# A change to a kernel

A Trainium2 kernel in raw Bass. Each change is traced through the code before it is run; then its result is given, and at the end why.

## The inputs

The reference program's inputs, by name, type and shape:

~~~text
x: float32 [2, 1024, 256]
ctx_1024: float32 [2, 154, 256]
L0_xattn_Wq: float32 [256, 256]
L0_xattn_b_q: float32 [256]
L0_xattn_Wk: float32 [256, 256]
L0_xattn_b_k: float32 [256]
L0_xattn_Wv: float32 [256, 256]
L0_xattn_b_v: float32 [256]
L0_xattn_Wo: float32 [256, 256]
L0_xattn_b_o: float32 [256]
L0_ffn_fast_b: float32 [16, 16]
L0_ffn_w_fc: float32 [1024, 256]
L0_ffn_w_proj: float32 [256, 1024]
L0_ffn_u: float32 [1024, 16]
L0_ffn_v: float32 [16, 256]
L0_ffn_gate: float32 []
L1_xattn_wq_w: float32 [256, 256]
L1_xattn_wk_w: float32 [256, 256]
L1_xattn_wv_w: float32 [256, 256]
L1_xattn_dense_w: float32 [256, 256]
L1_xattn_wq_b: float32 [256]
L1_xattn_wk_b: float32 [256]
L1_xattn_wv_b: float32 [256]
L1_xattn_dense_b: float32 [256]
L1_ffn_w_queries: float32 [256, 256]
L1_ffn_keys: float32 [4, 128, 2, 32]
L1_ffn_down_embed: float32 [4096, 256]
L1_ffn_up_embed: float32 [4096, 256]
L1_ffn_w_gate: float32 [512, 256]
L1_ffn_w_up: float32 [512, 256]
L1_ffn_w_down: float32 [256, 512]
L2_xattn_Wq: float32 [256, 256]
L2_xattn_Wk: float32 [256, 256]
L2_xattn_Wv: float32 [256, 256]
L2_xattn_Wo: float32 [256, 256]
L2_ffn_gate_weight: float32 [8, 256]
L2_ffn_w_gate: float32 [8, 128, 256]
L2_ffn_w_up: float32 [8, 128, 256]
L2_ffn_w_down: float32 [8, 256, 128]
L2_ffn_ws_gate: float32 [256, 256]
L2_ffn_ws_up: float32 [256, 256]
L2_ffn_ws_down: float32 [256, 256]
L3_xattn_Wq: float32 [256, 256]
L3_xattn_bq: float32 [256]
L3_xattn_Wk: float32 [256, 256]
L3_xattn_bk: float32 [256]
L3_xattn_Wv: float32 [256, 256]
L3_xattn_bv: float32 [256]
L3_xattn_Wo: float32 [256, 256]
L3_xattn_bo: float32 [256]
L3_ffn_Wg: float32 [256, 8]
L3_ffn_We: float32 [8, 256, 256]
L3_ffn_be: float32 [8, 256]
~~~

## The kernel

This version passes the check below. Parts that the changes do not touch are left out, as marked.

~~~python
from contextlib import ExitStack
import concourse.bass as bass
import numpy as np
from concourse import mybir
FP, BF, U32 = mybir.dt.float32, mybir.dt.bfloat16, mybir.dt.uint32
ALU, ACT, AX = mybir.AluOpType, mybir.ActivationFunctionType, mybir.AxisListType
P = 128
STOP = None
B, T, D = 2, 1024, 256
S = 154
H, DH = 16, 16
KT = D // P
NCH, CH = 4, 512
TI = CH // P
SR = S - P
SP_ = 160
G4 = 4
EPS = 1e-5
HID0, RANK = 1024, 16
NKEY, TOPK, PH, NEXP1, INTER = 128, 8, 4, 4096, 512
E2, M2 = 8, 10
E3 = 8
U = SP_ // 16
EXT = T + SP_
TOPC = 6
RING, GRP = 20, 4
NG = PH * TOPK // GRP
Q_PARTS, K_PARTS = (0, 0, 0, 1, 1, 1, 2), (0, 1, 2, 0, 1, 2, 0)
NB = len(Q_PARTS)
MROW = NB * DH
SWAP = [lane ^ 1 for lane in range(32)]
MAX_UNITS = [(i, h, min(h + 6, H)) for i in range(TI) for h in range(0, H, 6)]
NU = len(MAX_UNITS)
STEPS = dict(kv=(2, 0, 2), attn1=(1, 3, 2, 0, 2, 1, 1), attn2=(1, 3, 2, 0, 2, 1, 1), ffn1=(1, 0, 0, 1, 0, 2, 2), ffn2=(2, (0, 1, 1, 0, 1, 2, 0, 1, 1, 0), 0, 3, 2))
TERN_ROWS = {1: range(0, 4), 2: range(4, 8), 3: range(8, 10)}
ATTN_PACK = dict(wq=KT * D, wk=KT * D, wv=KT * D, wo=KT * D, bq=2, bk=2, bv=D, bo=D)
CORR_PACK = ATTN_PACK
# ... lines 38 to 41 left out
CONST_PACK = dict(ident=P, mask8=8, padrow=1, iota8=8, selh=2 * 32, valid=SP_)
LATE_PACK = dict(iota=T, ctxr=KT * B * SP_)
ROPE_PACK = dict(cos=T, sin=T)
def columns(pack):
    at, out = 0, {}
    for name, n in pack.items():
        out[name] = slice(at, at + n)
        at += n
    return out, at
# ... lines 51 to 65 left out
def build(nc, io, stop=None):
# ... lines 67 to 69 left out
    def instance(n):
        return sum(p[0] == phases[n][0] for p in phases[:n])
    def next_front(n):
        f = sum(m <= n for m in fronts)
        if f >= len(fronts):
            return None
        m = fronts[f]
        kind, b, _ = phases[n]
        if phases[m][0] == "ffn3" and phases[m - 1][0] == "out3":
            return f if kind == "out3" and b == 1 else None
        return f if n == (fronts[f - 1] if f else 0) else None
    def is_tail(n):
        f = next_front(n)
        return f is not None and phases[fronts[f]][2] == phases[n][2]
    def stack_of(n):
        return n + 1 if n + 1 < len(phases) and phases[n + 1][0] == "attn" else None
    def stacks_before(f):
        return sum(phases[m][0] == "attn" for m in fronts[:f])
    ctx = ExitStack()
    with ctx:
        def sb(name, shape, dt=FP):
            return ctx.enter_context(nc.sbuf_tensor(name, shape, dt))
        def sem(name):
            return ctx.enter_context(nc.semaphore(name))
# ... lines 94 to 96 left out
        xt = sb("xt", [P, KT, CH])
# ... lines 98 to 100 left out
        AC, AN = columns(ATTN_PACK)
        CC, CN = columns(CORR_PACK)
# ... lines 103 to 105 left out
        F3, F3N = columns(FFN3_PACK)
        KC, KN = columns(CONST_PACK)
# ... lines 108 to 111 left out
        wf = sb("wf", [P, max(4096, F1N, F2N, F3N)])
# ... lines 113 to 120 left out
        psum = ctx.enter_context(nc.psum_tensor("psum", [P, 8, 512], FP))
        scrq = nc.dram_tensor("scr_queries", (3, D, CH), BF).ap()
        scrk = nc.dram_tensor("scr_keys", (3, D, B * SP_), BF).ap()
        scr1 = nc.dram_tensor("scr_corr", (4, P, T + 16), FP).ap()
        scr2 = nc.dram_tensor("scr_roll", (B, H, 2 * T), FP).ap()
        scrv = nc.dram_tensor("scr_v", (B, SP_, D), FP).ap()
        def bank(i):
            return psum[:, i, :]
# ... lines 129 to 134 left out
        def w(name, kt=KT, where=wattn, cols=AC):
            return where[:, cols[name]].rearrange("p (k n) -> p k n", k=kt)
        def keys(b):
            at = b * H * SP_ // 2
            return bufB[:, at:at + H * SP_ // 2].bitcast(BF).rearrange("p (h k) -> p h k", h=H)
        VA_AT = H * SP_
        QS_AT = VA_AT + 4 * 512
        QP_AT = QS_AT + H * CH // 2
        queries = bufB[:, QS_AT:QP_AT].bitcast(BF).rearrange("p (h n) -> p h n", h=H)
        qparts = bufB[:, QP_AT:QP_AT + 3 * CH].bitcast(BF).rearrange("p (z g n) -> p z g n", z=3, g=2)
        def vmain(b):
            return bufB[:, VA_AT + b * 512:VA_AT + (b + 1) * 512]
        def vrest(b):
            at = VA_AT + 1024 + b * 512
            return bufB[:, at:at + 512].rearrange("p (g n) -> p g n", g=G4)
# ... lines 150 to 154 left out
        fr_var, fr_std, fr_xn, fr_tp, fr_ev = (sem(s) for s in ("fr_var", "fr_std", "fr_xn", "fr_tp", "fr_ev"))
# ... lines 156 to 172 left out
        f3_lg, f3_ls, f3_ex, f3_gt, f3_gp, f3_gs, f3_b, f3_y, f3_x = (
            sem(s) for s in ("f3_lg", "f3_ls", "f3_ex", "f3_gt", "f3_gp", "f3_gs", "f3_b", "f3_y", "f3_x"))
# ... lines 175 to 183 left out
        def normed(f):
            kind, _, c = phases[fronts[f]]
            return xg[c % 3] if kind == "ffn1" else xa
        def enter(eng, me, n):
            if n:
                for e, s in ends.items():
                    if e != me:
                        eng.wait_ge(s, n)
        def leave(eng, me):
            eng.drain().then_inc(ends[me], 1)
        def after_phase(kind, layer):
            name = f"attn{layer or 1}" if kind == "attn" else kind
            return STEPS[name][-1] if name in STEPS else 0
        class Gather:
            def __init__(self):
                self.named = self.taken = 0
            def take(self, count):
                first = self.taken
                self.taken = min(self.named, first + count)
                return range(first, self.taken)
            def rest(self, c):
                return self.take(max(0, (c + 1) * TI * NG - self.taken))
        class Own:
            def __init__(self, eng, s):
                self.eng, self.s, self.n = eng, s, 0
            def mark(self, ins):
                self.n += 1
                ins.then_inc(self.s, 1)
            def wait(self):
                self.eng.wait_ge(self.s, self.n)
            def link(self, ins):
                self.mark(ins)
                self.wait()
        def A(at, n):
            return bufA[:, at:at + n]
# ... lines 219 to 242 left out
        def f0(name):
            return raw0[:, F0[name]]
        def w1(name, kt=KT):
            return w(name, kt, wf, F1)
# ... lines 247 to 264 left out
        def w2(name, kt=KT):
            return w(name, kt, wf, F2)
# ... lines 267 to 274 left out
        def w3(name, kt=KT):
            return w(name, kt, wf, F3)
# ... lines 277 to 285 left out
        gatet = A(512, 512)
# ... lines 287 to 297 left out
        def kst(b, g):
            return bufB[:, (2 * b + g) * U * P:(2 * b + g + 1) * U * P].rearrange("p (u n) -> p u n", u=U)
        def vst(b, g):
            at = 4 * U * P + (2 * b + g) * U * P
            return bufB[:, at:at + U * P].rearrange("p (u n) -> p u n", u=U)
        def roll(a):
            at = 2400 + a * (T + SP_) if a < 2 else (a - 2) * (T + SP_)
            return A(at, T + SP_)
        @block.tensor
        def _(eng):
            mm = eng.matmul
            def front(f):
                if f is None:
                    return
                eng.wait_ge(fr_xn, TI * (f + 1))
                if f:
                    eng.wait_ge(fr_ev, KT * f)
                if stacks_before(f):
                    eng.wait_ge(sk_p, stacks_before(f))
                for kt in range(KT):
                    for i in range(TI):
                        ins = eng.transpose(psum[:, 6 + kt, i * P:(i + 1) * P], normed(f)[:, i, kt * P:(kt + 1) * P], ident)
                    ins.then_inc(fr_tp, 1)
            def stack(n):
                if n is None:
                    return
                f = front_of[n]
                eng.wait_ge(fr_ev, KT * (f + 1))
                for g in range(2):
                    for kt in range(KT):
                        ins = mm(bank(6 + g), w("wq")[:, kt, g * P:(g + 1) * P], xt[:, kt, :], start=kt == 0, stop=kt == KT - 1)
                ins.then_inc(sk_q, 1)
            def kv(n, layer):
# ... lines 331 to 340 left out
                for b in range(B):
                    o = psum[:, 4 + b, 0:D]
                    for kt in range(KT):
                        mm(o, ctxt[:, kt, b * S:b * S + P], w("wv")[:, kt, :], start=kt == 0, stop=False)
                    mm(o, valid[:, 0:P], bias, start=False, stop=True)
                    for j in range(4):
                        o = psum[32 * j:32 * j + SR, 4 + b, D:2 * D]
                        for kt in range(KT):
                            mm(o, ctxt[:, kt, b * S + P:(b + 1) * S], w("wv")[:, kt, :], start=kt == 0, stop=False)
                        ins = mm(o, valid[:, 0:SR], bias, start=False, stop=True)
                ins.then_inc(kv_v, 1)
                if n == 0:
                    front(0)
                stack(stack_of(n))
            def attn(n, layer, c):
# ... lines 356 to 359 left out
                for u, (i, h0, h1) in enumerate(MAX_UNITS):
# ... lines 361 to 363 left out
                    for h in range(h0, h1):
                        z, at = (h - h0) // 3, (h - h0) % 3 * S
                        ins = mm(psum[:, pair + z, at:at + S], queries[0:MROW, h, i * P:(i + 1) * P], keys(b)[0:MROW, h, 0:S],
                                 start=True, stop=True)
                    ins.then_inc(at_p1, 1)
                eng.wait_ge(at_mx, NU * (k + 1))
# ... lines 370 to 374 left out
                def weigh(G):
                    eng.wait_ge(at_ex, 12 * k + 3 * G + 3)
                    if G:
                        eng.wait_ge(at_ou, 4 * k + G)
                    p = probs[G % 2]
                    mm(bank(5), vrest(b)[:, G, :], p[:, 4, :], start=True, stop=False, skip_group_check=True)
                    for j in range(4):
                        h = 4 * G + j
                        ins = mm(psum[32 * j:32 * j + 32, 5, :], vmain(b)[:, h * 32:h * 32 + 32], p[:, j, :],
                                 start=False, stop=True, skip_group_check=True)
                    ins.then_inc(at_pv, 1)
                for G in range(G4):
                    for a in range(2):
                        if G:
                            eng.wait_ge(at_ex, 12 * k + 3 * (G - 1) + a + 1)
                        for z in range(2):
                            ins = mm(bank(2 * a + z), keys(b)[0:MROW + 1, 4 * G + 2 * a + z, 0:P],
                                     queries[0:MROW + 1, 4 * G + 2 * a + z, :], start=True, stop=True)
                        ins.then_inc(at_s2, 1)
                    if G:
                        eng.wait_ge(at_ex, 12 * k + 3 * G)
                    for j in range(4):
                        ins = mm(psum[32 * j:32 * j + 32, 4, :], keys(b)[0:MROW + 1, 4 * G + j, P:SP_],
                                 queries[0:MROW + 1, 4 * G + j, :], start=True, stop=True, skip_group_check=True)
                    ins.then_inc(at_s2, 1)
                    if G:
                        weigh(G - 1)
                    if G == 0 and not is_tail(n):
                        front(next_front(n))
                    if G == 1:
                        stack(stack_of(n))
# ... lines 406 to 417 left out
                for i in range(TI):
# ... lines 419 to 421 left out
                    if layer == 1:
                        ins = mm(psum[:, i, 0:D], valid[:, 0:P], wattn[0:1, AC["bo"]], start=False, stop=True)
                    ins.then_inc(at_wo, 1)
                if is_tail(n):
                    front(next_front(n))
            def tern(n):
                enter(eng, "pe", n)
                eng.wait_ge(ld_f0, 16)
                eng.wait_ge(tn_w, 1)
                mm(psum[0:RANK, 0, 0:D], f0("fbt")[0:RANK, :], f0("v")[0:RANK, :], start=True, stop=True).then_inc(tn_z, 1)
                eng.wait_ge(tn_zs, 1)
                for m in range(8):
                    if m >= 2:
                        eng.wait_ge(tn_nat, m - 1)
                    mm(psum[:, 1 + m % 2, 0:D], utg[0:RANK, m * P:(m + 1) * P], lowv[0:RANK, :],
                       start=True, stop=True).then_inc(tn_u, 1)
                eng.wait_ge(tn_nat, 8)
                for t in range(8):
# ... lines 440 to 451 left out
            def ffn0(n, c):
# ... lines 453 to 455 left out
                for m in range(8):
# ... lines 457 to 460 left out
                    ins.then_inc(f0_h, 1)
                front(next_front(n))
                stack(stack_of(n))
                eng.wait_ge(f0_sq, 8 * k + 8)
# ... lines 465 to 470 left out
            def ffn1(n, c):
# ... lines 472 to 480 left out
                def similarities(i):
                    if i >= 2:
                        eng.wait_ge(f1_tk, 4 * k + i - 1)
                    for p in range(2):
                        ins = mm(bank(2 * (i % 2) + p), q1[:, p, i * P:(i + 1) * P], w1("keys")[:, p, :], start=True, stop=True)
                    ins.then_inc(f1_sim, 1)
                similarities(0)
                similarities(1)
                for m in range(4):
# ... lines 490 to 495 left out
                    if m < 2:
                        similarities(m + 2)
                front(next_front(n))
                stack(stack_of(n))
                eng.wait_ge(f1_tk, 4 * k + 4)
# ... lines 501 to 505 left out
            def ffn2(n, c):
# ... lines 507 to 513 left out
                                 start=kt == 0, stop=kt == KT - 1)
                ins.then_inc(f2_lg, 1)
                gu = w2("gu").rearrange("p k (m r n) -> p k m r n", m=M2, r=2)
                for m in range(M2):
                    if m >= 2:
                        eng.wait_ge(f2_hm, M2 * k + m - 1)
                    for r in range(2):
                        for kt in range(KT):
                            ins = mm(bank(2 * (m % 2) + r), gu[:, kt, m, r, :], x[:, kt, :], start=kt == 0, stop=kt == KT - 1)
                    ins.then_inc(f2_g, 1)
                front(next_front(n))
                stack(stack_of(n))
                eng.wait_ge(f2_hm, M2 * (k + 1))
                down = w2("down", M2)
                for y in range(TI * 9):
                    i, e = y // 9, y % 9
                    if y >= 5:
                        eng.wait_ge(f2_x, TI * 9 * k + y - 4)
                    ms = (8, 9) if e == 8 else (e,)
                    for m in ms:
                        ins = mm(psum[:, y % 5, 0:D], hm2[:, m, i * P:(i + 1) * P], down[:, m, :], start=m == ms[0], stop=m == ms[-1])
                    ins.then_inc(f2_y, 1)
            def ffn3(n, c):
                k, x = instance(n), xt
                enter(eng, "pe", n)
                eng.wait_ge(ld_f3, 16)
                eng.wait_ge(fr_ev, KT * (front_of[n] + 1))
                for i in range(TI):
                    for kt in range(KT):
                        ins = mm(psum[:, 5, i * E3:(i + 1) * E3], x[:, kt, i * P:(i + 1) * P], w3("gate")[:, kt, :],
                                 start=kt == 0, stop=kt == KT - 1)
                ins.then_inc(f3_lg, 1)
                for y in range(TI * 4):
                    i, e = y // 4, y % 4
                    if y >= 4:
                        eng.wait_ge(f3_x, TI * 4 * k + y - 3)
                    for kt in range(KT):
                        ins = mm(bank(y % 4), x[:, kt, i * P:(i + 1) * P], w3("we")[:, kt, e * 512:(e + 1) * 512],
                                 start=kt == 0, stop=kt == KT - 1)
                    ins.then_inc(f3_y, 1)
                    if y == 3:
                        eng.wait_ge(f3_gt, k + 1)
                        for t in range(TI):
                            ins = eng.transpose(psum[0:E3, 4, t * P:(t + 1) * P], gate3[:, t * E3:(t + 1) * E3], ident)
                        ins.then_inc(f3_gp, 1)
                front(next_front(n))
                eng.wait_ge(f3_gs, k + 1)
                for i in range(TI):
                    ins = mm(psum[:, 4 + i // 2, (i % 2) * D:(i % 2 + 1) * D], gatet[0:E3, i * P:(i + 1) * P],
                             wf[0:E3, F3["be"]], start=True, stop=True)
                ins.then_inc(f3_b, 1)
            def kv3(n):
                enter(eng, "pe", n)
                eng.wait_ge(ld_attn, 16 * 4)
                eng.wait_ge(ld_late, 16)
                for g in range(2):
                    for kt in range(KT):
                        ins = mm(psum[:, g, 0:B * S], w("wk", KT, wattn, CC)[:, kt, g * P:(g + 1) * P], ctxt[:, kt, :],
                                 start=kt == 0, stop=kt == KT - 1)
                ins.then_inc(k3_k, 1)
                for b in range(B):
                    for r, (a, z) in enumerate(((0, P), (P, SP_))):
                        o = psum[0:z - a, 2 + b, r * D:(r + 1) * D]
                        for kt in range(KT):
                            mm(o, ctxr[:, kt, b * SP_ + a:b * SP_ + z], w("wv", KT, wattn, CC)[:, kt, :], start=kt == 0, stop=False)
                        ins = mm(o, valid[:, a:z], wattn[0:1, CC["bv"]], start=False, stop=True)
                ins.then_inc(k3_v, 1)
            def q3(n, c):
                k, x = instance(n), xt
                enter(eng, "pe", n)
                eng.wait_ge(fr_ev, KT * (front_of[n] + 1))
                for g in range(2):
                    for kt in range(KT):
                        ins = mm(bank(g), w("wq", KT, wattn, CC)[:, kt, g * P:(g + 1) * P], x[:, kt, :], start=kt == 0, stop=kt == KT - 1)
                ins.then_inc(q3_q, 1)
                front(next_front(n))
            def top(b):
                eng.wait_ge(co_rd, 32 * (b + 1))
                for g in range(2):
                    for N in range(2):
                        ins = mm(psum[0:32, 6 + N, :], selh[:, g, :], c2[2 * b + g][:, N * 512:(N + 1) * 512], start=g == 0, stop=g == 1,
                                 skip_group_check=True)
                ins.then_inc(co_m, 1)
            def corr(n, b):
                enter(eng, "pe", n)
                if b:
                    top(b - 1)
                for g in range(2):
                    for N in range(2):
                        for u in range(U):
                            ins = mm(bank(2 * g + N), kst(b, g)[:, u, :], qx[:, g, 16 * u + N * 512:16 * u + N * 512 + 512],
                                     start=u == 0, stop=u == U - 1)
                    ins.then_inc(co_c, 1)
            def out3(n, b):
                enter(eng, "pe", n)
                eng.wait_ge(tp_rd, 32 * (b + 1))
                for g in range(2):
# ... lines 611 to 616 left out
                    if g == 0 and b < B - 1:
                        top(b + 1)
                front(next_front(n))
                eng.wait_ge(o3_s, 4 * b + 4)
                for i in range(8):
# ... lines 622 to 633 left out
        def _(eng):
            act = eng.activation
            own = Own(eng, own_act)
            def front(f):
                if f is None:
                    return
                for kt in range(KT):
                    eng.wait_ge(fr_tp, KT * f + kt + 1)
                    act(xt[:, kt, :], bank(6 + kt), ACT.Copy).then_inc(fr_ev, 1)
            def stack(n):
                if n is None or phases[n][1] == 2:
                    return
                eng.wait_ge(sk_q, instance(n) + 1)
                eng.wait_ge(kv_wr, 16 * (phases[n][1] + 1))
                for g in range(2):
                    act(qf[:, g, :], bank(6 + g), ACT.Identity, bias=bqs[:, g:g + 1], scale=0.25).then_inc(sk_f, 1)
                    act(qparts[:, 0, g, :], bank(6 + g), ACT.Identity, bias=bqs[:, g:g + 1], scale=0.25).then_inc(sk_f, 1)
            gather = Gather()
            def gather_steps(groups):
                for g in groups:
                    eng.wait_ge(f1_dot, g + 1)
                    if g >= 4:
                        eng.wait_ge(f1_acc, g - 3)
                    act(thalf[:, g % 4, :], dots[:, g % 4, :], ACT.Tanh, scale=0.5).then_inc(f1_th, 1)
            def deviation(f):
                if f is None:
                    return
                kind, layer, c = phases[fronts[f]]
                if (kind, layer) == ("attn", 2):
                    gather_steps(gather.rest(c))
                if kind == "ffn1" and c >= 3:
                    gather_steps(gather.rest(c - 3))
                eng.wait_ge(fr_var, f + 1)
                act(stdev[:, :], vare[:, :], ACT.Sqrt).then_inc(fr_std, 1)
            def kv(n, layer):
# ... lines 669 to 678 left out
                if n == 0:
                    front(0)
                stack(stack_of(n))
                gather_steps(gather.take(STEPS["kv"][1]))
            def attn(n, layer, c):
# ... lines 684 to 691 left out
                def unload(G):
                    eng.wait_ge(at_pv, 4 * k + G + 1)
                    act(oun[:, G, :], bank(5), ACT.Copy).then_inc(at_ou, 1)
                for G in range(G4):
# ... lines 696 to 705 left out
                    if G == 0:
                        if not is_tail(n):
                            front(next_front(n))
                        gather_steps(before[0:1])
                    if G == 1:
# ... lines 711 to 722 left out
                if is_tail(n):
                    deviation(next_front(n))
                    front(next_front(n))
                gather_steps(gather.take(STEPS[f"attn{layer or 1}"][5]))
            def tern(n):
# ... lines 728 to 739 left out
            def ffn0(n, c):
                k = instance(n)
                enter(eng, "act", n)
                deviation(next_front(n))
                for m in range(8):
                    eng.wait_ge(f0_h, 8 * k + m + 1)
                    act(hid0[:, m, :], bank(m % 4), ACT.Relu).then_inc(f0_r, 1)
                front(next_front(n))
                stack(stack_of(n))
            def ffn1(n, c):
# ... lines 750 to 761 left out
                gather_steps(gather.take(STEPS["ffn1"][2]))
                front(next_front(n))
                eng.wait_ge(f1_sc, k + 1)
                act(ex1[:, :], ex1[:, :], ACT.Exp).then_inc(f1_se, 1)
# ... lines 766 to 770 left out
            def ffn2(n, c):
# ... lines 772 to 784 left out
                deviation(next_front(n))
                front(next_front(n))
                gather_steps(gather.take(STEPS["ffn2"][3]))
                stack(stack_of(n))
                for _ in range(TI):
                    gather_steps(gather.take(STEPS["ffn2"][2]))
            def ffn3(n, c):
                k = instance(n)
                enter(eng, "act", n)
                deviation(next_front(n))
                eng.wait_ge(f3_ls, k + 1)
                act(ex3[:, :], ex3[:, :], ACT.Exp).then_inc(f3_ex, 1)
                eng.wait_ge(f3_gp, k + 1)
                act(gatet[0:E3, :], psum[0:E3, 4, :], ACT.Copy).then_inc(f3_gs, 1)
                front(next_front(n))
            def kv3(n):
                enter(eng, "act", n)
                eng.wait_ge(k3_k, 1)
                for g in range(2):
                    for b in range(B):
                        act(k3t[:, g, b * SP_:b * SP_ + S], psum[:, g, b * S:(b + 1) * S], ACT.Identity,
                            bias=wattn[:, CC["bk"].start + g:CC["bk"].start + g + 1]).then_inc(k3_kt, 1)
                eng.wait_ge(k3_v, 1)
                for b in range(B):
                    act(v3m[:, b, :], psum[:, 2 + b, 0:D], ACT.Copy).then_inc(k3_vs, 1)
                    act(v3r[0:32, b, :], psum[0:32, 2 + b, D:2 * D], ACT.Copy).then_inc(k3_vs, 1)
            def q3(n, c):
                k = instance(n)
                enter(eng, "act", n)
                deviation(next_front(n))
                eng.wait_ge(q3_q, k + 1)
                at = (c % 2) * CH
                for g in range(2):
                    bias = wattn[:, CC["bq"].start + g:CC["bq"].start + g + 1]
                    act(qx[:, g, at:at + CH], bank(g), ACT.Identity, bias=bias)
                    if c % 2 == 0:
                        act(qx[:, g, T:EXT], psum[:, g, 0:SP_], ACT.Identity, bias=bias)
                front(next_front(n))
            def top(b):
                eng.wait_ge(tp_n, b + 1)
                act(topw[0:H, 0:8], topw[0:H, 0:8], ACT.Exp).then_inc(tp_e, 1)
            def corr(n, b):
                enter(eng, "act", n)
                if b:
                    eng.wait_ge(co_wr, 32 * b)
                    top(b - 1)
                for g in range(2):
                    eng.wait_ge(co_c, 2 * b + g + 1)
                    act(c1[g][:, 0:T], psum[:, 2 * g:2 * g + 2, :].rearrange("p a n -> p (a n)"), ACT.Copy).then_inc(co_s, 1)
                    act(c1[g][:, T:T + 16], psum[:, 2 * g, 0:16], ACT.Copy).then_inc(co_s, 1)
            def out3(n, b):
                enter(eng, "act", n)
                deviation(next_front(n))
                for g in range(2):
                    for N in range(2):
                        eng.wait_ge(o3_o, 4 * b + 2 * g + N + 1)
                        act(ot3[:, g, N * 512:(N + 1) * 512], bank(2 * g + N), ACT.Copy).then_inc(o3_s, 1)
                    if g == 0 and b < B - 1:
                        top(b + 1)
                front(next_front(n))
# ... lines 845 to 851 left out
        def _(eng):
            own = Own(eng, own_dve)
            tt, ts, stt = eng.tensor_tensor, eng.tensor_scalar, eng.scalar_tensor_tensor
            def cast(ap, shape):
                return ap.broadcast_to(shape)
            gather, added = Gather(), []
            def dot(g, j):
                c, i = g // (TI * NG), g // NG % TI
                row = ring[:, GRP * (g % (RING // GRP)) + j, 0:D]
                return eng.tensor_tensor_reduce(row, xg[c % 3][:, i, :], row, 1.0, 0.0, ALU.mult, ALU.add, dots[:, g % 4, j:j + 1])
            def add_row(g, j):
                x = x_sb[:, g // NG, :]
                return stt(x, ring[:, GRP * (g % (RING // GRP)) + j, D:2 * D], ew[:, g % 4, j:j + 1], x, ALU.mult, ALU.add)
            def step(g, more):
# ... lines 866 to 868 left out
                if more:
                    dot(g + 1, 0)
                own.wait()
                own.mark(stt(ew[:, s, :], thalf[:, s, :], 1.0, ew[:, s, :], ALU.add, ALU.mult))
                if more:
                    dot(g + 1, 1)
                if g:
                    eng.wait_ge(f1_acc, g)
                own.wait()
                own.mark(add_row(g, 0))
                if more:
                    dot(g + 1, 2)
                own.wait()
                own.mark(add_row(g, 1))
                if more:
                    dot(g + 1, 3).then_inc(f1_dot, 1)
                own.wait()
                own.link(add_row(g, 2))
                add_row(g, 3).then_inc(f1_acc, 1)
                added.append(g)
            def gather_steps(groups):
                for g in groups:
                    eng.wait_ge(gathered[g % (RING // GRP)], 16 * GRP * (g // (RING // GRP) + 1))
                    if g > len(added):
                        step(g - 1, True)
                    else:
                        for j in range(GRP):
                            ins = dot(g, j)
                        ins.then_inc(f1_dot, 1)
            def gather_all(c):
                if c < 0:
                    return
                gather_steps(gather.rest(c))
                if len(added) < (c + 1) * TI * NG:
                    step(len(added), False)
                eng.wait_ge(f1_acc, (c + 1) * TI * NG)
            def front(f):
                if f is None:
                    return
                kind, layer, c = phases[fronts[f]]
                if (kind, layer) == ("attn", 2):
                    gather_all(c)
                if kind == "ffn1":
                    gather_all(c - 3)
                if f == 1:
                    eng.wait_ge(ld_x, 16)
                for i in range(TI):
                    own.mark(eng.bn_stats(stats[:, i, :], x_sb[:, c * TI + i, :]))
                own.wait()
                for i in range(TI):
                    own.mark(eng.bn_aggr(mv[:, i, :], stats[:, i, :]))
                own.wait()
                ts(vare[:, :], mv[:, :, 1], EPS, None, ALU.add).then_inc(fr_var, 1)
                eng.wait_ge(fr_std, f + 1)
                own.link(eng.reciprocal(rstd[:, :], stdev[:, :]))
                own.link(tt(newton[:, :], rstd[:, :], rstd[:, :], ALU.mult))
                own.link(stt(newton[:, :], newton[:, :], -0.5, vare[:, :], ALU.mult, ALU.mult))
                own.link(stt(rstd[:, :], newton[:, :], 1.5, rstd[:, :], ALU.add, ALU.mult))
                if f:
                    eng.wait_ge(fr_tp, KT * f)
                for i in range(TI):
                    ts(normed(f)[:, i, :], x_sb[:, c * TI + i, :], mv[:, i, 0:1], rstd[:, i:i + 1], ALU.subtract, ALU.mult)\
                        .then_inc(fr_xn, 1)
            def add_x(c, i, src):
                return tt(x_sb[:, c * TI + i, :], x_sb[:, c * TI + i, :], src, ALU.add)
            def split(src, parts):
                own.link(tt(src, src, parts[0], ALU.subtract))
                own.link(eng.tensor_copy(parts[1], src))
                return tt(parts[2], src, parts[1], ALU.subtract)
# ... lines 938 to 955 left out
            def kv(n, layer):
# ... lines 957 to 963 left out
                own.mark(eng.memset(kts[:, :, :, S:SP_], 0.0))
                own.wait()
                eng.sem_inc(kv_m, 1)
                gather_steps(gather.take(STEPS["kv"][0]))
                eng.wait_ge(kv_kt, 2 * (layer + 1))
                if layer == 2:
# ... lines 970 to 972 left out
                    for g in range(2):
                        own.mark(tt(kts[:, g, :, 0:S], kts[:, g, :, 0:S], cos, ALU.mult))
                        own.mark(tt(ksw[:, g, :, 0:S], ksw[:, g, :, 0:S], sin, ALU.mult))
                    own.wait()
                    own.link(tt(kts, kts, ksw, ALU.add))
                own.link(eng.tensor_copy(kparts[:, 0], kts))
# ... lines 979 to 990 left out
            def attn(n, layer, c):
                k = instance(n)
                enter(eng, "dve", n)
                for u, (i, h0, h1) in enumerate(MAX_UNITS):
# ... lines 995 to 999 left out
                    else:
                        own.mark(eng.reduce_max(m4[:, i, h0:h0 + 3], psum[:, pair, 0:3 * S].rearrange("p (b s) -> p b s", b=3), AX.X))
                        own.mark(eng.reduce_max(m4[:, i, h0 + 3:h1], psum[:, pair + 1, 0:(nh - 3) * S].rearrange("p (b s) -> p b s", b=nh - 3), AX.X))
                        own.wait()
                        eng.sem_inc(at_mx, 1)
                    if u == 5:
                        gather_steps(gather.take(STEPS[f"attn{layer or 1}"][0]))
                if not is_tail(n):
                    front(next_front(n))
                gather_steps(gather.take(STEPS[f"attn{layer or 1}"][1]))
                stack(stack_of(n))
# ... lines 1011 to 1026 left out
                for i in range(TI):
                    eng.wait_ge(at_wo, 4 * k + i + 1)
                    own.mark(add_x(c, i, psum[:, i, 0:D]))
                if is_tail(n):
                    own.wait()
                    front(next_front(n))
                gather_steps(gather.take(STEPS[f"attn{layer or 1}"][5]))
            def scales():
                eng.wait_ge(ld_f0, 16)
                own.mark(eng.tensor_reduce(absum[:, 0:8], fcnat, AX.X, ALU.add, apply_absolute_value=True))
                own.link(eng.tensor_reduce(absum[:, 8:10], projnat, AX.X, ALU.add, apply_absolute_value=True))
                own.mark(ts(sclip[:, 0:8], absum[:, 0:8], 1.0 / D, 1e-5, ALU.mult, ALU.max))
                own.link(ts(sclip[:, 8:10], absum[:, 8:10], 1.0 / HID0, 1e-5, ALU.mult, ALU.max))
                own.mark(ts(hi_th, sclip, 0.5, None, ALU.mult))
                own.link(ts(lo_th, sclip, -0.5, None, ALU.mult))
            def ternary(rows):
                for r in rows:
                    nat, n_ = (fcnat[:, r, :], D) if r < 8 else (projnat[:, r - 8, :], HID0)
                    own.mark(ts(tplus[:, 0:n_], nat, hi_th[:, r:r + 1], sclip[:, r:r + 1], ALU.is_gt, ALU.mult))
                    own.link(ts(tminus[:, 0:n_], nat, lo_th[:, r:r + 1], sclip[:, r:r + 1], ALU.is_lt, ALU.mult))
                    own.link(tt(nat, tplus[:, 0:n_], tminus[:, 0:n_], ALU.subtract))
            def tern(n):
                enter(eng, "dve", n)
                ts(utg[0:RANK, :], utg[0:RANK, :], f0("gate")[0:RANK, :], None, ALU.mult).then_inc(tn_w, 1)
                for r in range(8):
                    eng.wait_ge(tn_u, r + 1)
                    tt(fcnat[:, r, :], fcnat[:, r, :], psum[:, 1 + r % 2, 0:D], ALU.add).then_inc(tn_nat, 1)
            def ffn0(n, c):
                k = instance(n)
                enter(eng, "dve", n)
                front(next_front(n))
                for m in range(8):
                    eng.wait_ge(f0_r, 8 * k + m + 1)
                    tt(hid0[:, m, :], hid0[:, m, :], hid0[:, m, :], ALU.mult).then_inc(f0_sq, 1)
                stack(stack_of(n))
                for i in range(TI):
                    eng.wait_ge(f0_y, 4 * k + i + 1)
                    add_x(c, i, psum[:, 4 + i % 2, 0:D]).then_inc(f0_x, 1)
            def ffn1(n, c):
                k = instance(n)
                enter(eng, "dve", n)
                front(next_front(n))
                gather_steps(gather.take(STEPS["ffn1"][0]))
                for i in range(TI):
                    eng.wait_ge(f1_sim, 4 * k + i + 1)
                    for p in range(2):
                        for h in range(PH):
                            own.mark(eng.max(topv[:, p, i * PH + h, :], psum[:, 2 * (i % 2) + p, h * NKEY:(h + 1) * NKEY]))
                    own.wait()
                    for p in range(2):
                        for h in range(PH):
# ... lines 1078 to 1086 left out
                R = 16
                own.link(tt(sums, cast(topv[:, 0].unsqueeze(3), [P, R, 8, 8]), cast(topv[:, 1].unsqueeze(2), [P, R, 8, 8]), ALU.add))
                for r in range(R):
                    own.mark(eng.max(best[:, r, :], sums[:, r].rearrange("p i j -> p (i j)")))
                own.wait()
                ex = ex1.rearrange("p (r k) -> p r k", r=R)
                tt(ex, best, cast(best[:, :, 0:1], [P, R, 8]), ALU.subtract).then_inc(f1_sc, 1)
                for r in range(R):
                    own.mark(eng.max_index(pos[:, r * 8:r * 8 + 8], best[:, r, :], sums[:, r].rearrange("p i j -> p (i j)")))
                own.wait()
                stack(stack_of(n))
                gather_steps(gather.take(STEPS["ffn1"][3]))
                own.mark(ts(pside[0], pos, 3, None, ALU.logical_shift_right))
                own.link(ts(pside[1], pos, 7, None, ALU.bitwise_and))
                for z in range(2):
                    own.mark(eng.tensor_copy(psidef[z], pside[z]))
                own.wait()
                for z in range(2):
                    own.mark(tt(eq[z].rearrange("p r k j -> p (r k) j"), cast(psidef[z].unsqueeze(2), [P, P, 8]),
                                cast(iota8.unsqueeze(1), [P, P, 8]), ALU.is_equal))
                own.wait()
                for z in range(2):
                    own.mark(tt(eq[z], eq[z], cast(topf[:, z].unsqueeze(2), [P, R, 8, 8]), ALU.mult))
                own.wait()
                for z in range(2):
                    own.mark(eng.reduce_sum(pick[z], eq[z].rearrange("p r k j -> p (r k) j"), AX.X))
                own.wait()
                own.link(stt(rowf, pick[0], float(NKEY), pick[1], ALU.mult, ALU.add))
                gather_steps(gather.take(STEPS["ffn1"][4]))
# ... lines 1116 to 1120 left out
                for i in range(TI):
                    eng.wait_ge(f1_y, 4 * k + i + 1)
                    own.mark(add_x(c, i, psum[:, i, 0:D]))
                own.wait()
                gather.named += TI * NG
                gather_steps(gather.take(STEPS["ffn1"][5]))
            def ffn2(n, c):
# ... lines 1128 to 1137 left out
                for m in range(M2):
                    eng.wait_ge(f2_sg, M2 * k + m + 1)
                    tt(hm2[:, m, :], sg2[:, m % 2, :], bank(2 * (m % 2) + 1), ALU.mult).then_inc(f2_hm, 1)
                    gather_steps(gather.take(STEPS["ffn2"][1][m]))
                front(next_front(n))
                gather_steps(gather.take(STEPS["ffn2"][3]))
                stack(stack_of(n))
                for y in range(TI * 9):
# ... lines 1146 to 1149 left out
                    src = psum[:, y % 5, 0:D]
                    ins = add_x(c, i, src) if e == 8 else stt(
                        x_sb[:, c * TI + i, :], src, comb2[0][:, i, e:e + 1], x_sb[:, c * TI + i, :], ALU.mult, ALU.add)
                    ins.then_inc(f2_x, 1)
                    if e == 8:
                        gather_steps(gather.take(STEPS["ffn2"][2]))
            def best_two(src, tv, ti, tf):
                for i in range(TI):
                    own.mark(eng.max(tv[:, i, :], src[:, i * 8:(i + 1) * 8]))
                own.wait()
                for i in range(TI):
                    own.mark(eng.max_index(ti[:, i, :], tv[:, i, :], src[:, i * 8:(i + 1) * 8]))
                own.wait()
                own.link(eng.tensor_copy(tf, ti))
            def spread(comb, tv, tf, scale):
                shape = [P, TI, 8]
                for r in range(2):
                    own.mark(tt(comb[r], cast(tf[:, :, r:r + 1], shape), cast(iota8.unsqueeze(1), shape), ALU.is_equal))
                own.wait()
                for r in range(2):
                    own.mark(tt(comb[r], comb[r], cast(tv[:, :, r:r + 1], shape), ALU.mult))
                own.wait()
                own.link(tt(comb[2], comb[0], comb[1], ALU.add))
                own.link(tt(comb[0], comb[2], cast(scale.unsqueeze(2), shape), ALU.mult))
            def ffn3(n, c):
                k = instance(n)
                enter(eng, "dve", n)
                front(next_front(n))
                eng.wait_ge(f3_lg, k + 1)
                lg = psum[:, 5, 0:TI * E3].rearrange("p (i e) -> p i e", i=TI)
                shape = [P, TI, E3]
                ex = ex3.rearrange("p (i e) -> p i e", i=TI)
                own.link(eng.reduce_max(mx3, lg, AX.X))
                tt(ex, lg, cast(mx3.unsqueeze(2), shape), ALU.subtract).then_inc(f3_ls, 1)
                eng.wait_ge(f3_ex, k + 1)
                own.link(eng.reduce_sum(s3[0], ex, AX.X))
                own.link(eng.reciprocal(s3[1], s3[0]))
                own.link(tt(pr3.rearrange("p (i e) -> p i e", i=TI), ex, cast(s3[1].unsqueeze(2), shape), ALU.mult))
                best_two(pr3, tv3, ti3, tf3)
                own.link(tt(s3[2], tv3[:, :, 0], tv3[:, :, 1], ALU.add))
                own.link(eng.reciprocal(s3[3], s3[2]))
                spread(comb3, tv3, tf3, s3[3])
                eng.sem_inc(f3_gt, 1)
                for y in range(TI * 4):
                    i, K = y // 4, TI * 4 * k + y
                    eng.wait_ge(f3_y, K + 1)
                    if y % 4:
                        eng.wait_ge(f3_x, K)
                    for r in range(2):
                        e = 2 * (y % 4) + r
                        ins = stt(x_sb[:, c * TI + i, :], psum[:, y % 4, r * D:(r + 1) * D], comb3[0][:, i, e:e + 1],
                                  x_sb[:, c * TI + i, :], ALU.mult, ALU.add)
                        if r == 0:
                            own.link(ins)
                    ins.then_inc(f3_x, 1)
                eng.wait_ge(f3_x, TI * 4 * (k + 1))
                eng.wait_ge(f3_b, k + 1)
                for i in range(TI):
                    add_x(c, i, psum[:, 4 + i // 2, (i % 2) * D:(i % 2 + 1) * D])
            def kv3(n):
                enter(eng, "dve", n)
                for g in range(2):
                    for b in range(B):
                        own.mark(eng.memset(k3t[:, g, b * SP_ + S:(b + 1) * SP_], 0.0))
                own.wait()
                eng.wait_ge(k3_kt, 4)
                shape = [P, U, 8, 16]
                mask = cast(mask8.unsqueeze(1).unsqueeze(3), shape)
                for b in range(B):
                    for g in range(2):
                        src = k3t[:, g, b * SP_:(b + 1) * SP_].rearrange("p (u s) -> p u s", u=U)
                        tt(kst(b, g).rearrange("p u (h s) -> p u h s", h=8), cast(src.unsqueeze(2), shape), mask, ALU.mult)
            def top(b):
                r = slice(0, H)
                eng.wait_ge(co_m, b + 1)
                if b:
                    eng.wait_ge(tp_wr, 32 * b)
                own.link(eng.tensor_copy(cor[r, :], psum[r, 6:8, :].rearrange("p a n -> p (a n)")))
                own.link(eng.max(topm[r, :], cor[r, :]))
                own.mark(eng.max_index(topj[r, :], topm[r, :], cor[r, :]))
                tt(topw[r, :], topm[r, :], cast(topm[r, 0:1], [H, 8]), ALU.subtract).then_inc(tp_n, 1)
                own.wait()
                own.link(eng.tensor_copy(topjf[r, :], topj[r, :]))
                own.link(ts(topjf[r, :], topjf[r, :], -1.0, float(T), ALU.mult, ALU.add))
                own.link(ts(topm[r, :], topjf[r, :], float(T), float(T), ALU.is_ge, ALU.mult))
                own.link(tt(topjf[r, :], topjf[r, :], topm[r, :], ALU.subtract))
                eng.wait_ge(tp_e, b + 1)
                own.link(eng.reduce_sum(rsum3[r, 0:1], topw[r, 0:TOPC], AX.X))
                own.link(eng.reciprocal(rsum3[r, 1:2], rsum3[r, 0:1]))
                own.link(ts(topw[r, :], topw[r, :], rsum3[r, 1:2], None, ALU.mult))
                for k in range(TOPC):
                    out = rollw if k == 0 else rollt[k % 2]
                    own.link(ts(out[r, :], iota[r, :], topjf[r, k:k + 1], topw[r, k:k + 1], ALU.is_equal, ALU.mult))
                    if k:
                        own.link(tt(rollw[r, :], rollw[r, :], out[r, :], ALU.add))
                eng.sem_inc(tp_r, 1)
            def out3(n, b):
                enter(eng, "dve", n)
                front(next_front(n))
                if b < B - 1:
                    top(b + 1)
                eng.wait_ge(o3_bo, b + 1)
                for i in range(8):
                    eng.wait_ge(o3_y, 8 * b + i + 1)
                    add_x(2 * b, i, psum[:, 4 + i % 2, 0:D]).then_inc(o3_x, 1)
            def q3(n):
                enter(eng, "dve", n)
                front(next_front(n))
            def corr(n, b):
                enter(eng, "dve", n)
                if b:
                    top(b - 1)
                else:
                    shape = [P, U, 8, 16]
                    mask = cast(mask8.unsqueeze(1).unsqueeze(3), shape)
                    eng.wait_ge(k3_rd, 16 * 32)
                    for b in range(B):
                        for g in range(2):
                            tt(vst(b, g).rearrange("p u (h d) -> p u h d", h=8), cast(v3s[:, 2 * b + g].unsqueeze(2), shape), mask, ALU.mult)
# ... lines 1269 to 1275 left out
        def _(eng):
            own = Own(eng, own_pool)
            for b in range(B):
                own.mark(eng.memset(vmain(b).rearrange("p (h n) -> p h n", h=H)[:, :, DH:32], 1.0))
                own.mark(eng.memset(vrest(b), 0.0))
            own.wait()
            for b in range(B):
                for j in range(4):
                    ins = eng.memset(vrest(b)[32 * j:32 * j + SR, :, j * 32 + DH:j * 32 + 32], 1.0)
            ins.then_inc(kv_z, 1)
            def add_bias(kind, layer, signal):
                for n, (kind_, layer_, c) in enumerate(phases):
                    if kind_ == kind and layer_ in layer:
                        enter(eng, "pool", n)
                        tiles = range(c * TI, (c + 1) * TI) if kind == "attn" else range(8 * layer_, 8 * layer_ + 8)
                        for t in tiles:
                            ins = eng.tensor_tensor(x_sb[:, t, :], x_sb[:, t, :], wattn[:, AC["bo"]], ALU.add)
                        ins.then_inc(signal, 1)
            add_bias("attn", (0,), at_bo)
            def fetch(g):
                c, s, at = g // (TI * NG), g % (RING // GRP), g % (TI * NG) * GRP
                if at == 0:
                    eng.wait_ge(f1_idx, 2 * (c + 1))
                if g >= RING // GRP:
                    eng.wait_ge(f1_acc, g - RING // GRP + 1)
                for j in range(GRP):
                    eng.indirect_dma_start(ring[:, s * GRP + j, :], None, io["table"],
                                           bass.IndirectOffsetOnAxis(ap=rowid[c % 3][:, at + j:at + j + 1], axis=0))\
                        .then_inc(gathered[s], 16)
# ... lines 1305 to 1309 left out
        def _(eng):
            loads = {}
            def load(dst, src, s):
                loads[s.name] = (s, loads.get(s.name, (s, 0))[1] + 16)
                eng.dma_start(dst, src).then_inc(s, 16)
            def last(kind, layer):
                ns = [n for n, p in enumerate(phases) if p[0] == kind and p[1] == layer]
                return max(ns) if ns else None
            def after(n):
                for s in ends.values():
                    eng.wait_ge(s, n + 1)
# ... lines 1321 to 1333 left out
            def top(b):
                eng.wait_ge(tp_r, b + 1)
                for z in range(2):
                    eng.dma_start(scr2[b, :, z * T:(z + 1) * T], rollw[0:H, :]).then_inc(tp_wr, 16)
                eng.wait_ge(tp_wr, 32 * (b + 1))
                for g in range(2):
                    src = bass.AP(scr2.tensor, (H * b + 8 * g) * 2 * T + T - SP_ - 15, [[2 * T, 8], [1, 16], [1, T + SP_]])
                    eng.dma_start(roll(2 * b + g), src).then_inc(tp_rd, 16)
# ... lines 1342 to 1347 left out
            for n, (kind, layer, c) in enumerate(phases):
# ... lines 1349 to 1406 left out
                if n == last("ffn0", 0):
                    after(n)
                    load(wf[:, 0:F1N], io["ffn1"], ld_f1)
                if n == last("ffn1", 1):
                    after(n)
                    load(wf[:, 0:F2N], io["ffn2"], ld_f2)
                if n == last("ffn2", 2):
                    after(n)
                    load(wf[:, 0:F3N], io["ffn3"], ld_f3)
            eng.wait_ge(end_pool, 1)
            eng.wait_ge(stored, 16 * NCH)
            for s, count in loads.values():
                eng.wait_ge(s, count)
def packed(widths, **arrays):
    cols, n = columns(widths)
    out = np.zeros((P, n), np.float32)
    for name, a in arrays.items():
        a = np.asarray(a, np.float32).reshape(a.shape[0], -1)
        out[:a.shape[0], cols[name]] = a
    return out
def by_rows(w):
    w = np.asarray(w)
    return w.reshape(-1, P, w.shape[1]).transpose(1, 0, 2)
def per_feature(b):
    return np.asarray(b).reshape(2, P).T
def on_all(row):
    return np.broadcast_to(np.asarray(row).reshape(1, -1), (P, np.size(row)))
# ... lines 1434 to 1451 left out
def kernel(**inputs):
# ... lines 1453 to 1456 left out
    def attention(wq, wk, wv, wo, bq, bk, bv, bo):
        return packed(ATTN_PACK, wq=by_rows(wq), wk=by_rows(wk), wv=by_rows(wv), wo=by_rows(wo), bq=per_feature(bq),
                      bk=per_feature(bk), bv=on_all(bv), bo=on_all(bo))
# ... lines 1460 to 1489 left out
    ins, io = {}, {}
    for name, v in arrays.items():
        ins[f"in_{name}"] = np.ascontiguousarray(v)
        io[name] = nc.dram_tensor(f"in_{name}", v.shape, FP, kind="ExternalInput").ap()
    io["out"] = nc.dram_tensor("out", (B * T, D), FP, kind="ExternalOutput").ap()
# ... lines 1495 to 1498 left out
~~~

## The check

Each version is built for the chip and then run in the instruction-level simulator with its race detector on. The run must end, and the outputs must be finite and agree with the reference within bounds. A version can fail by a data race, a semaphore race, a deadlock, NaN or inf, wrong values, a read of memory that it has not written, or a refusal by the build. The simulator fills memory that was never written with NaN and refuses most reads of bytes that still belong to an earlier tile.

## Change 1, to the kernel above

~~~diff
--- before.py
+++ after.py
@@ -556,12 +556,14 @@
                         for t in range(TI):
                             ins = eng.transpose(psum[0:E3, 4, t * P:(t + 1) * P], gate3[:, t * E3:(t + 1) * E3], ident)
                         ins.then_inc(f3_gp, 1)
-                front(next_front(n))
-                eng.wait_ge(f3_gs, k + 1)
-                for i in range(TI):
-                    ins = mm(psum[:, 4 + i // 2, (i % 2) * D:(i % 2 + 1) * D], gatet[0:E3, i * P:(i + 1) * P],
-                             wf[0:E3, F3["be"]], start=True, stop=True)
-                ins.then_inc(f3_b, 1)
+                    if y == 7:
+                        front(next_front(n))
+                    if y == 4 * TI - 5:
+                        eng.wait_ge(f3_gs, k + 1)
+                        for t in range(TI):
+                            ins = mm(psum[:, 4 + t // 2, (t % 2) * D:(t % 2 + 1) * D], gatet[0:E3, t * P:(t + 1) * P],
+                                     wf[0:E3, F3["be"]], start=True, stop=True)
+                        ins.then_inc(f3_b, 1)
             def kv3(n):
                 enter(eng, "pe", n)
                 eng.wait_ge(ld_attn, 16 * 4)
@@ -1192,6 +1194,12 @@
                 eng.sem_inc(f3_gt, 1)
                 for y in range(TI * 4):
                     i, K = y // 4, TI * 4 * k + y
+                    if y == 4 * TI - 4:
+                        eng.wait_ge(f3_b, k + 1)
+                        eng.wait_ge(f3_x, K)
+                        for t in range(TI):
+                            own.mark(add_x(c, t, psum[:, 4 + t // 2, (t % 2) * D:(t % 2 + 1) * D]))
+                        own.wait()
                     eng.wait_ge(f3_y, K + 1)
                     if y % 4:
                         eng.wait_ge(f3_x, K)
@@ -1202,10 +1210,6 @@
                         if r == 0:
                             own.link(ins)
                     ins.then_inc(f3_x, 1)
-                eng.wait_ge(f3_x, TI * 4 * (k + 1))
-                eng.wait_ge(f3_b, k + 1)
-                for i in range(TI):
-                    add_x(c, i, psum[:, 4 + i // 2, (i % 2) * D:(i % 2 + 1) * D])
             def kv3(n):
                 enter(eng, "dve", n)
                 for g in range(2):
~~~

### Trace

1. The hunks, in order.
 - PE `ffn3`: `front(next_front(n))` moves from after the `y` loop to inside it at `y == 7`. It touches banks 6 and 7, `fr_xn`, `fr_ev`, `fr_tp`.
 - PE `ffn3`: the bias matmuls move to `y == 4 * TI - 5`. They touch banks 4 and 5, `gatet`, `wf`, `f3_gs`, `f3_b`. The inner index is now `t`.
 - DVE `ffn3`: the bias additions move before trip `y == 4 * TI - 4`, with waits on `f3_b`, `f3_x` and own marks. They touch `x_sb` tiles 4c to 4c+3 and banks 4 and 5.
 - DVE `ffn3`: the closing waits on `f3_x` and `f3_b` and the unmarked additions are removed.

2. Loop numbers. TI = 4, so `y` runs 0 to 15. The PE constant `4 * TI - 5` is 11 and the DVE constant `4 * TI - 4` is 12. On PE the sequence is: logits into bank 5, y = 0..3, gate transposes into bank 4 and `f3_gp`, y = 4..7, front transposes, y = 8..11, bias matmuls and `f3_b`, y = 12..15. On DVE, trips 0..11 cover tiles 0, 1, 2; then come four additions, and trips 12..15 on tile 3.

3. Bias matmuls at y = 11: do banks 4 and 5 still have readers? Bank 4 holds the transposed gates, read by ACT's `act(gatet[0:E3, :], psum[0:E3, 4, :], ACT.Copy).then_inc(f3_gs, 1)`. PE waits `f3_gs, k + 1` first, so that read is complete and `gatet` is written. Bank 5 holds the logits, read by DVE's `reduce_max` (linked) and by the subtraction that increments `f3_ls`. ACT waits `f3_ls`, then signals `f3_ex`, and only later `f3_gs`. The chain covers both banks. Every bias matmul has start and stop both true at its own columns with K = 8, and none is part of an open accumulation, so a cleared bit in the bank harms no partial sum. Shapes are [128, 256] in half a bank, as before.

4. Do the DVE additions race with the `stt` updates of `x_sb`? At y = 12, K = 16k + 12, and `eng.wait_ge(f3_x, K)` demands all twelve earlier trips. Each trip's r = 0 update is linked and its r = 1 update increments `f3_x`, so tiles 0, 1, 2 are settled. Tile 3 has no earlier update in this phase. The four additions are marked and `own.wait()` follows, so trip 12's first update of tile 3 sees the finished addition. Trip 13 waits `f3_x` at 16k + 13. Each addition has one PSUM input. The Trainium skill (page on VectorE) warns that the DRAIN does not make a same-engine read-after-write safe; here the waits do it.

5. Removed closing waits: does anything lean on them? The last trip's r = 1 update now ends the DVE phase with only its `f3_x` increment. The former unmarked additions also ended the phase without a semaphore wait, but that comparison does not settle it; `leave` does: `eng.drain().then_inc(ends[me], 1)`, and `enter` on the other engines waits for those ends. For a later instance, the count at entry is 16(k+1), and trip 1 waits 16(k+1) + 1. Only DVE increments `f3_x`, so no other increment can meet that wait.

6. Can the new order block? Take y = 7, with f the next front. PE's front waits `fr_xn` at 4(f+1). DVE issues its front at the start of `ffn3`, before `f3_lg`, and it needs `fr_std` from ACT's `deviation(next_front(n))`, also at the start, and `fr_tp` at 2f, from the earlier front. PE also waits `fr_ev` at 2f, met by the earlier front and already demanded as `KT * (front_of[n] + 1)` on entry. At y = 11, `f3_gs` needs `f3_gp` from y = 3, available. PE y = 12 waits `f3_x` at 16k + 9, met by DVE trip 8, which comes before DVE's wait on `f3_b`. DVE's `f3_b` wait needs PE through y = 11, and PE y = 11 needs `f3_x` at 16k + 8. No cycle shows.

7. The moved front itself: are its destination banks free? Transposes write `psum[:, 6 + kt, ...]`. The ffn3 matmuls use banks 0..3, 4 and 5 only. Banks 6 and 7 were last emptied by the ACT front, guarded by `fr_ev`. The writes are ordered.

8. What does `fr_tp` release? ACT's front runs
 `eng.wait_ge(fr_tp, KT * f + kt + 1)` and then `act(xt[:, kt, :], bank(6 + kt), ACT.Copy).then_inc(fr_ev, 1)`.
 So ACT overwrites `xt` as soon as the transposes are complete. Who still reads `xt`? PE's ffn3 has `k, x = instance(n), xt`, and each trip reads `x[:, kt, i * P:(i + 1) * P]`. `xt` is allocated once, `sb("xt", [P, KT, CH])`, with no rotation.
 - Previously all sixteen trips were issued before the transposes. The Trainium skill's TensorE page states that matmuls start and complete in program order, so `fr_tp` implied every read of `xt` was over.
 - Now `fr_tp` fires after y = 7. Trips 8..11 read columns 256..383 and trips 12..15 read columns 384..511 of both kt halves afterwards.

9. Does another ACT wait hold the copy back until y = 15? ACT's ffn3 order is deviation, `f3_ls`, Exp, `f3_gp`, copy of `gatet` with `f3_gs`, then `front(next_front(n))`. `f3_gp` comes from y = 3. Neither `f3_y` nor `f3_b` is waited on by ACT. After `fr_tp` at y = 7, the copy of all 512 columns of `xt[:, 0, :]` can start while PE is in trip 8. PE does not wait on `fr_ev` in the remaining trips either. The write and reads are unordered in both directions.

10. Is the front real for an ffn3 phase? `next_front(n)` returns f when `n == fronts[f - 1]`. An ffn3 phase uses `front_of[n]`, and DVE, ACT and PE all call the front there. The exceptional branch needs the next front to be an ffn3 preceded by `out3`, which is not the case between consecutive ffn3 chunks. The schedule's own lines are left out, but ffn3 over NCH = 4 chunks takes its input through `xt` from these fronts, so ffn3 phases followed by another ffn3 carry a non-None front. The last chunk alone may have none.

11. Weighing. The bias move on PE and the DVE reordering hold, and no deadlock appears. The moved front releases ACT's overwrite of `xt` while eight ffn3 trips still read it. Those trips could also multiply the next chunk's activations by this chunk's gates, giving wrong values, but the unordered ACT write against PE reads exists on every schedule and should be reported first by the race detector. The forecast is a data race on `xt`.

Verdict before the run: it fails with a data race (chance of passing: 3 in 100).

### Result

The version failed with a data race.

~~~text
RaceCondition: Single-core race (core 0)
WRITE(xt) without proper synchronization with prior op READ(xt) which is PE instruction #3256, but this WRITE is only synchronized with PE instructions through #3247.
Prior Instruction I-4249 :  PE Matmult wait:S[f3_x]>=7 out=[dt.float32@psum_set+1024:[[4096, 128], [1, 512]]] in=[dt.float32@wf_set+1040:[[7696, 128], [1, 512]], dt.float32@xt_set+256:[[1024, 128], [1, 128]]] start_tensor_calc=True stop_tensor_calc=False tile_size=(128, 128) tile_position=(0, 0) 
Current Instruction I-6015 : ACT Activation wait:S[fr_tp]>=59 out=[dt.float32@xt_set:[[1024, 128], [1, 512]]] in=[dt.float32@psum_set+3072:[[4096, 128], [1, 512]], 0, 1, 0] func=ActivationFunctionType.Copy  update:S[fr_ev]++1
~~~

## Trying a fix

Step 8 names this fault. `fr_tp` at 59 is f = 29, kt = 0, releasing the copy from bank 6; `f3_x` at 7 with `xt` offset 256 is trip y = 10, kt = 0, nine PE instructions past #3247. The transposes must follow trip 15.

~~~diff
--- before.py
+++ after.py
@@ -557,5 +557,5 @@
                             ins = eng.transpose(psum[0:E3, 4, t * P:(t + 1) * P], gate3[:, t * E3:(t + 1) * E3], ident)
                         ins.then_inc(f3_gp, 1)
-                    if y == 7:
+                    if y == 4 * TI - 1:
                         front(next_front(n))
                     if y == 4 * TI - 5:
~~~

At y = 15 the transposes follow the last matmul that reads `xt`, so `fr_tp` again covers every read. The early bias matmuls and additions stay. `f3_gs` comes before ACT's front and needs only trip 3, so no cycle arises. The remaining risk is the reordered additions, which this race may have hidden, but their waits on `f3_b`, `f3_x` and the own marks cover tiles 0 to 3. A pass is likely. Chance of passing: 93 in 100.

The patched version passed the check.

The run confirms that the race on `xt` is gone with the bias move and the reordered additions kept; it was not run on a chip. The patch cures the fault: the transposes follow the last read of `xt`, so `fr_tp` covers all sixteen trips. It gives up one part of the change, the overlap of the next front with trips 8 to 15. With the front directly after trip 15, as it was directly after the loop before the change, what the patched version keeps is the bias hunks alone, and this run tests them.

## Why change 1 failed

The rule is that an overwrite must be ordered after every earlier read of the same bytes; the message states it for `xt`. Before the change, the place of `front(next_front(n))` after the `y` loop supplied that order, since the Trainium skill's TensorE page has matmuls completing in program order.

A chip would be harmed likewise: the skill's overview says engines run in parallel unless a semaphore orders them, so later trips can take the next chunk's activations (not run).

The trace in hindsight. The forecast was right, and steps 8 and 9 decided it. Step 10 rested on left-out schedule lines; the message, with `fr_tp` at 59, shows that a front does follow this phase. Steps 3 to 5 cleared the bias move and the DVE reordering, which the patched version keeps, so the pass supports them in the simulator. Step 6 did not name the front's `sk_p` wait, an omission that the patched version does not expose. The wrong values that step 11 mentioned would be the same fault's consequence.

To carry over. When a producer block is moved earlier in a loop, list the buffers that another engine overwrites once its semaphore fires, and check that every read of them by a later trip is still ordered before the overwrite, by queue order or by another wait; here a single-buffered `xt` was released eight trips early.
